# A change to a kernel

A Trainium2 kernel in raw Bass. Each change is traced through the code before it is run; then its result is given, and at the end why.

## The inputs

From the reference program:

~~~python
kernel_name = 'mk_vit_tower_d1_tok_img1024_r4_2f1231'
~~~

The reference program's inputs, by name, type and shape:

~~~text
x: float32 [16, 3, 96, 96]
L0_tok_W: float32 [256, 768]
L0_tok_b: float32 [256]
L0_tok_cls_token: float32 [1, 1, 256]
L0_tok_pos_embedding: float32 [1, 37, 256]
L0_attn_Wq: float32 [256, 1024]
L0_attn_Wk: float32 [256, 512]
L0_attn_Wv: float32 [256, 512]
L0_attn_Wo: float32 [1024, 256]
L0_ffn_shared_up: float32 [2, 128, 256]
L0_ffn_shared_down: float32 [2, 256, 128]
L0_ffn_routed_up: float32 [16, 128, 256]
L0_ffn_routed_down: float32 [16, 256, 128]
L0_ffn_router_w: float32 [16, 256]
~~~

## The kernel

This version passes the check below. Parts that the changes do not touch are left out, as marked.

~~~python
from contextlib import ExitStack
import concourse.bass as bass
from concourse import mybir
F32 = mybir.dt.float32
F32R = mybir.dt.float32r
BF16 = mybir.dt.bfloat16
ALU = mybir.AluOpType
ACT = mybir.ActivationFunctionType
AX_X = mybir.AxisListType.X
P = 128
IMAGES, PATCHES, TOKENS = 16, 36, 37
HALVES = 2
HT = IMAGES // HALVES * TOKENS
T = IMAGES * TOKENS
GROUPS = (3, 3, 2)
TILES = HALVES * len(GROUPS)
TN = [g * TOKENS for g in GROUPS] * HALVES
T0 = [sum(TN[:i]) for i in range(TILES)]
TMAX = max(TN)
HID = 256
KH = HID // P
KP = 3 * 16 * 16 // P
D = 128
NH, NKV = 8, 4
ROPED = NH + NKV
QUAD = 4
NSHARED, NROUTED, TOPK = 2, 16, 4
NEXP = NSHARED + NROUTED
EXPW = KH * P + HID
EARLY = NEXP // 2
SPLIT_RING = 4
ACT_RING = 3
SPLITS = 3
PADS = 4
MASKED = -1.0e30
EPS = 1e-5
QKV = (NH + 2 * NKV) * D
CHUNK = 512
SCALE = float(D) ** -0.5
def build(nc, xT, wpT, aux_w, aux_sel, w_qkv, w_o, w_ffn, w_r, cos_t, sin_t, ident_in, mask_in, sel_in, out):
    outer = ExitStack()
    with outer:
        def sb(name, shape, dt=F32, scope=outer):
            return scope.enter_context(nc.sbuf_tensor(name, shape, dt))
        def sem(name):
            return outer.enter_context(nc.semaphore(name))
# ... lines 47 to 91 left out
        wqkv_sb = sb("wqkv_sb", [P, KH, QKV], F32, att)
# ... lines 93 to 106 left out
        yT = sb("yT", [P, KH, T], F32, ffn)
        ffn.close()
        bank = [outer.enter_context(nc.psum_tensor(f"bank{n}", [P, CHUNK], F32)) for n in range(8)]
# ... lines 110 to 113 left out
        l_qkv = [sem(f"l_qkv{c}") for c in range(QKV // CHUNK)]
# ... lines 115 to 136 left out
        hnT_kept = sem("hnT_kept")
        hi_made = sem("hi_made")
        lo_made = sem("lo_made")
# ... lines 140 to 145 left out
        v_kept = sem("v_kept")
# ... lines 147 to 154 left out
        pT_kept = sem("pT_kept")
        pv_made = sem("pv_made")
        pv_kept = sem("pv_kept")
# ... lines 158 to 176 left out
        exp_lo_made = sem("exp_lo_made")
# ... lines 178 to 183 left out
        y_made = sem("y_made")
        yT_kept = sem("yT_kept")
        y_turned = sem("y_turned")
        out_made = sem("out_made")
        def raw_expert(e):
            return ffn_a[:, e, :] if e < EARLY else ffn_b[:, e - EARLY, :]
        EXPERT_LOADS = [(0, 3), (3, 6), (6, 9), (9, 12), (12, 15), (15, 18)]
        ROPE_ORDER = [0, 8, 1, 2, 9, 3, 4, 10, 5, 6, 11, 7]
        def rope_unit(n):
            return n // ROPED, ROPE_ORDER[n % ROPED]
# ... lines 194 to 199 left out
        def rows(i):
            return slice(T0[i], T0[i] + TN[i])
        def half(b):
            return slice(b * HT, (b + 1) * HT)
        def quad(buf, i, c):
            return buf[0:TN[i], i % 2, QUAD * c:QUAD * c + QUAD, 0:TN[i]]
        def quad_bank(n, i):
            return bank[n][0:TN[i], 0:QUAD * TN[i]].rearrange("p (h t) -> p h t", h=QUAD)
        def per_head(buf, i, c):
            return buf[0:TN[i], i, QUAD * c:QUAD * c + QUAD].unsqueeze(2).broadcast_to([TN[i], QUAD, TN[i]])
        NU = NEXP * HALVES
        def gated_before(u):
            return max(0, u - NSHARED * HALVES)
        block = outer.enter_context(nc.Block())
        @block.sync
        def _(sp):
            for b in range(HALVES):
                for k in range(2):
                    ks = slice(k * KP // 2, (k + 1) * KP // 2)
                    if b == 0:
                        sp.dma_start(wp_sb[:, ks, :], wpT[:, ks, :]).then_inc(l_wp[k], 16)
                    sp.dma_start(x_sb[:, b, ks, :], xT[:, b, ks, :]).then_inc(l_x[b][k], 16)
            for c in (0, 2, 1, 3):
                cs = slice(c * CHUNK, (c + 1) * CHUNK)
                sp.dma_start(wqkv_sb[:, :, cs], w_qkv[:, c, :, :]).then_inc(l_qkv[c], 16)
            sp.dma_start(wo_sb[:], w_o).then_inc(l_wo, 16)
            for n, (a, z) in enumerate(EXPERT_LOADS):
                if a == EARLY:
                    sp.wait_ge(qk_made, HALVES * ROPED)
                    sp.wait_ge(v_made, TILES)
                dst = ffn_a[:, a:z, :] if a < EARLY else ffn_b[:, a - EARLY:z - EARLY, :]
                sp.dma_start(dst, w_ffn[:, a:z, :]).then_inc(l_ffn[n], 16)
            for i in range(TILES):
                sp.wait_ge(out_made, i + 1)
                sp.dma_start(out[rows(i), :], h[0:TN[i], i, :]).then_inc(s_out, 16)
            sp.wait_ge(s_out, 16 * TILES)
        @block.gpsimd
        def _(pool):
            for n, c in enumerate((0, 2, 1, 3)):
                cs = slice(c * CHUNK, (c + 1) * CHUNK)
                pool.wait_ge(l_qkv[c], 16)
                pool.wait_ge(qkv_hi_made, n + 1)
                nc.gpsimd.tensor_tensor(wqkv_lo[:, :, cs], wqkv_sb[:, :, cs], wqkv_hi[:, :, cs].bitcast(F32),
                                        ALU.subtract).then_inc(qkv_lo_made, 1)
            def sine(n):
                if n == 0:
                    pool.wait_ge(l_rope, 32)
                pool.wait_ge(qk_swapped, n + 1)
                nc.gpsimd.tensor_tensor(swapped[:, n % 3, :], swapped[:, n % 3, :], sin_sb[:],
                                        ALU.mult).then_inc(qk_sin, 1)
            def normalise(i):
                for c in range(2):
                    pool.wait_ge(sc_inv, 2 * i + c + 1)
                    pool.wait_ge(sc_exp, 2 * i + c + 1)
                    nc.gpsimd.tensor_tensor(quad(probs, i, c), quad(probs, i, c), per_head(sinv, i, c),
                                            ALU.mult).then_inc(sc_norm, 1)
            def low_parts(e):
                load = [n for n, (a, z) in enumerate(EXPERT_LOADS) if a <= e < z][0]
                pool.wait_ge(l_ffn[load], 16)
                pool.wait_ge(exp_hi_made, e + 1)
                nc.gpsimd.tensor_tensor(exp_lo[:, e % SPLIT_RING, :], raw_expert(e),
                                        exp_hi[:, e % SPLIT_RING, :].bitcast(F32),
                                        ALU.subtract).then_inc(exp_lo_made, 1)
            for n in range(ROPED):
                sine(n)
            for k in range(3):
                for n in range(ROPED + 4 * k, ROPED + 4 * k + 2):
                    sine(n)
                normalise(k)
                for n in range(ROPED + 4 * k + 2, ROPED + 4 * k + 4):
                    sine(n)
            for i in range(3, TILES):
                normalise(i)
            for e in range(NEXP):
                low_parts(e)
        @block.scalar
        def _(act_e):
            act_e.dma_start(auxw_sb[:], aux_w).then_inc(l_aux, 16)
            act_e.dma_start(auxs_sb[:], aux_sel).then_inc(l_aux, 16)
            act_e.dma_start(ident[:], ident_in).then_inc(l_const, 16)
# ... lines 280 to 284 left out
            def keep_tokens(i):
                act_e.wait_ge(tok_made, i + 1)
                nc.scalar.activation(h[0:TN[i], i, :], bank[i % 2][0:TN[i], 0:HID], ACT.Copy).then_inc(h_kept, 1)
            def inv_std(n):
                r = slice(0, TN[n % TILES])
                act_e.wait_ge(vare_made, n + 1)
                nc.scalar.activation(lnv[r, n:n + 1], vare[r, n:n + 1], ACT.Ln).then_inc(ln_made, 1)
                act_e.wait_ge(ln_made, n + 1)
                nc.scalar.activation(y0[r, n:n + 1], lnv[r, n:n + 1], ACT.Exp, scale=-0.5).then_inc(y0_made, 1)
            def keep_turned(n):
                i = n % TILES
                act_e.wait_ge(hnT_turned, n + 1)
                if n >= TILES:
                    act_e.wait_ge(lo_made, i + 1)
                src = bank[(2 if n < TILES else 4) + i % 2][:, 0:KH * TN[i]].rearrange("p (k t) -> p k t", k=KH)
                nc.scalar.activation(hnT[:, :, rows(i)], src, ACT.Copy).then_inc(hnT_kept, 1)
            def swap(n):
                act_e.wait_ge(qk_made, n + 1)
                if n >= 3:
                    act_e.wait_ge(qk_roped, n - 2)
                ps = bank[rope_bank(n)]
                nc.scalar.activation(swapped[0:64, n % 3, :], ps[64:128, 0:HT], ACT.Copy)
                nc.scalar.activation(swapped[64:128, n % 3, :], ps[0:64, 0:HT], ACT.Copy).then_inc(qk_swapped, 1)
            def keep_v(i):
                act_e.wait_ge(v_made, i + 1)
                nc.scalar.activation(v_sb[0:TN[i], i, :], bank[i % 2][0:TN[i], :], ACT.Copy).then_inc(v_kept, 1)
            def exps(i, c):
                act_e.wait_ge(sc_less, 2 * i + c + 1)
                nc.scalar.activation(quad(probs, i, c), quad(probs, i, c), ACT.Exp, scale=SCALE).then_inc(sc_exp, 1)
            def keep_pT(i):
                for c in range(2):
                    act_e.wait_ge(pT_turned, 2 * i + c + 1)
                    if i >= 2:
                        act_e.wait_ge(pv_made, 2 * (i - 2) + c + 1)
                    nc.scalar.activation(quad(probsT, i, c), quad_bank(6 + c, i), ACT.Copy).then_inc(pT_kept, 1)
            def keep_pv(i):
                for c in range(2):
                    act_e.wait_ge(pv_made, 2 * i + c + 1)
                    src = bank[c][:, 0:QUAD * TN[i]].rearrange("p (h t) -> p h t", h=QUAD)
                    nc.scalar.activation(heads_out[:, QUAD * c:QUAD * c + QUAD, rows(i)], src,
                                         ACT.Copy).then_inc(pv_kept, 1)
            def gelu(u):
                e, b = divmod(u, HALVES)
                act_e.wait_ge(up_made, u + 1)
                if u >= ACT_RING:
                    act_e.wait_ge(act_lo_made, u - ACT_RING + 1)
                nc.scalar.activation(act[:, u % ACT_RING, :], bank[u % 2][:, 0:HT], ACT.Gelu).then_inc(act_made, 1)
            def act_high(u):
                r = u % ACT_RING
                if u < NSHARED * HALVES:
                    act_e.wait_ge(act_made, u + 1)
                else:
                    act_e.wait_ge(act_gated, gated_before(u) + 1)
                if u >= ACT_RING:
                    act_e.wait_ge(y_made, u - ACT_RING + 1)
                nc.scalar.activation(act_hi[:, r, :], act[:, r, :], ACT.Copy).then_inc(act_hi_made, 1)
            act_e.preload_act_table_set("natural_log_exp_and_others")
            for i in range(TILES):
                keep_tokens(i)
                inv_std(i)
                if i:
                    keep_turned(i - 1)
            keep_turned(TILES - 1)
            for n in range(ROPED):
                swap(n)
            for i in range(TILES):
                keep_v(i)
            for k in range(3):
                if k:
                    keep_pT(k - 1)
                    exps(k, 0)
                    keep_pv(k - 1)
                    exps(k, 1)
                for n in range(4):
                    swap(ROPED + 4 * k + n)
                    if k == 0 and n < 2:
                        exps(k, n)
            exps(3, 0)
            exps(3, 1)
            keep_pT(2)
            keep_pv(2)
            inv_std(TILES)
            exps(4, 0)
            exps(4, 1)
            keep_pT(3)
            keep_pv(3)
            inv_std(TILES + 1)
            keep_turned(TILES)
            inv_std(TILES + 2)
            exps(5, 0)
            exps(5, 1)
            keep_pT(4)
            keep_pv(4)
            keep_turned(TILES + 1)
            inv_std(TILES + 3)
            keep_turned(TILES + 2)
            keep_pT(5)
            keep_pv(5)
            inv_std(TILES + 4)
            keep_turned(TILES + 3)
            inv_std(TILES + 5)
            keep_turned(TILES + 4)
            keep_turned(TILES + 5)
            act_e.wait_ge(r_less, 1)
            nc.scalar.activation(rexp[:, :, 0:NROUTED], rlog[:], ACT.Exp).then_inc(r_exp, 1)
            for u in range(NU):
                gelu(u)
                if u:
                    act_high(u - 1)
            act_high(NU - 1)
            for m in range(KH):
                act_e.wait_ge(y_made, NU - 1)
                nc.scalar.activation(yT[:, m, half(0)], bank[4 + m][:, 0:HT], ACT.Copy).then_inc(yT_kept, 1)
            act_e.wait_ge(y_made, NU)
            nc.scalar.activation(yT[:, 0, half(1)], bank[6][:, 0:HT], ACT.Copy).then_inc(yT_kept, 1)
            nc.scalar.activation(yT[:, 1, half(1)], bank[7][:, 0:HT], ACT.Copy).then_inc(yT_kept, 1)
        @block.vector
        def _(dve):
            def qkv_high(n, c):
                cs = slice(c * CHUNK, (c + 1) * CHUNK)
                dve.wait_ge(l_qkv[c], 16)
                nc.vector.tensor_copy(wqkv_hi[:, :, cs], wqkv_sb[:, :, cs]).then_inc(qkv_hi_made, 1)
            def norm_stats(n):
                i = n % TILES
                r = slice(0, TN[i])
                if n < TILES:
                    dve.wait_ge(h_kept, n + 1)
                else:
                    dve.wait_ge(h_added, i + 1)
                nc.vector.bn_stats(stats[r, n, :], h[r, i, :]).then_inc(stats_made, 1)
                dve.wait_ge(stats_made, n + 1)
                nc.vector.bn_aggr(mv[r, n, :], stats[r, n, :]).then_inc(mv_made, 1)
                dve.wait_ge(mv_made, n + 1)
                nc.vector.tensor_scalar(vare[r, n:n + 1], mv[r, n, 1:2], EPS, None, ALU.add).then_inc(vare_made, 1)
            def norm_apply(n):
                i = n % TILES
                r = slice(0, TN[i])
                dve.wait_ge(y0_made, n + 1)
                nc.vector.tensor_tensor(y0y0[r, n:n + 1], y0[r, n:n + 1], y0[r, n:n + 1],
                                        ALU.mult).then_inc(yy_made, 1)
                dve.wait_ge(yy_made, n + 1)
                nc.vector.tensor_scalar(vyy[r, n:n + 1], y0y0[r, n:n + 1], vare[r, n:n + 1], -0.5,
                                        ALU.mult, ALU.mult).then_inc(vyy_made, 1)
                dve.wait_ge(vyy_made, n + 1)
                nc.vector.scalar_tensor_tensor(out=rstd[r, n:n + 1], in0=vyy[r, n:n + 1], scalar=1.5,
                                               in1=y0[r, n:n + 1], op0=ALU.add, op1=ALU.mult).then_inc(rstd_made, 1)
                dve.wait_ge(rstd_made, n + 1)
                if n >= 2:
                    dve.wait_ge(hnT_turned, n - 1)
                nc.vector.tensor_scalar(hn[r, n % 2, :], h[r, i, :], mv[r, n, 0:1], rstd[r, n:n + 1],
                                        ALU.subtract, ALU.mult).then_inc(hn_made, 1)
            def split(n):
                i = n % TILES
                dve.wait_ge(hnT_kept, n + 1)
                if n >= TILES:
                    dve.wait_ge(qk_made, HALVES * ROPED)
                    dve.wait_ge(v_made, TILES)
                nc.vector.tensor_copy(hnT_hi[:, :, rows(i)], hnT[:, :, rows(i)]).then_inc(hi_made, 1)
                dve.wait_ge(hi_made, n + 1)
                nc.vector.tensor_tensor(hnT_lo[:, :, rows(i)], hnT[:, :, rows(i)],
                                        hnT_hi[:, :, rows(i)].bitcast(F32), ALU.subtract).then_inc(lo_made, 1)
            def cosine(n):
                b, head = rope_unit(n)
                if n == 0:
                    dve.wait_ge(l_rope, 32)
                dve.wait_ge(qk_swapped, n + 1)
                nc.vector.tensor_tensor(qk[:, head, half(b)], bank[rope_bank(n)][:, 0:HT], cos_sb[:],
                                        ALU.mult).then_inc(qk_cos, 1)
            def rope_add(n):
                b, head = rope_unit(n)
                dve.wait_ge(qk_cos, n + 1)
                dve.wait_ge(qk_sin, n + 1)
                nc.vector.tensor_tensor(qk[:, head, half(b)], qk[:, head, half(b)], swapped[:, n % 3, :],
                                        ALU.add).then_inc(qk_roped, 1)
            def less_max(i):
                for c in range(2):
                    dve.wait_ge(sc_made, 2 * i + c + 1)
                    nc.vector.tensor_reduce(smax[0:TN[i], i, QUAD * c:QUAD * c + QUAD], quad_bank(2 + c, i),
                                            AX_X, ALU.max).then_inc(sc_max, 1)
                for c in range(2):
                    dve.wait_ge(sc_max, 2 * i + c + 1)
                    if i >= 2:
                        dve.wait_ge(pT_turned, 2 * (i - 2) + c + 1)
                    nc.vector.tensor_tensor(quad(probs, i, c), quad_bank(2 + c, i), per_head(smax, i, c),
                                            ALU.subtract).then_inc(sc_less, 1)
            def inv_sum(i):
                for c in range(2):
                    dve.wait_ge(sc_exp, 2 * i + c + 1)
                    nc.vector.tensor_reduce(ssum[0:TN[i], i, QUAD * c:QUAD * c + QUAD], quad(probs, i, c),
                                            AX_X, ALU.add).then_inc(sc_sum, 1)
                for c in range(2):
                    dve.wait_ge(sc_sum, 2 * i + c + 1)
                    nc.vector.reciprocal(sinv[0:TN[i], i, QUAD * c:QUAD * c + QUAD],
                                         ssum[0:TN[i], i, QUAD * c:QUAD * c + QUAD]).then_inc(sc_inv, 1)
            def add_residual(i):
                dve.wait_ge(wo_made, i + 1)
                r = slice(0, TN[i])
                nc.vector.tensor_tensor(h[r, i, :], bank[4 + i % 2][r, 0:HID], h[r, i, :],
                                        ALU.add).then_inc(h_added, 1)
            def high_parts(e):
                load = [n for n, (a, z) in enumerate(EXPERT_LOADS) if a <= e < z][0]
                dve.wait_ge(l_ffn[load], 16)
                if e == 0:
                    dve.wait_ge(qk_made, HALVES * ROPED)
                    dve.wait_ge(v_made, TILES)
                if e >= SPLIT_RING:
                    dve.wait_ge(y_made, HALVES * (e - SPLIT_RING + 1))
                nc.vector.tensor_copy(exp_hi[:, e % SPLIT_RING, :], raw_expert(e)).then_inc(exp_hi_made, 1)
            def gates():
                logits = bank[2][0:TMAX, 0:TILES * NROUTED].rearrange("p (i r) -> p i r", i=TILES)
                spread = [TMAX, TILES, NROUTED]
                dve.wait_ge(rl_made, TILES)
                nc.vector.tensor_reduce(rmax[:], logits, AX_X, ALU.max).then_inc(r_max, 1)
                nc.vector.memset(rexp[:, :, NROUTED:], -1.0).then_inc(r_pads, 1)
                dve.wait_ge(r_max, 1)
                nc.vector.tensor_tensor(rlog[:], logits, rmax[:].unsqueeze(2).broadcast_to(spread),
                                        ALU.subtract).then_inc(r_less, 1)
                dve.wait_ge(r_exp, 1)
                dve.wait_ge(r_pads, 1)
                nc.vector.tensor_reduce(rsum[:], rexp[:, :, 0:NROUTED], AX_X, ALU.add).then_inc(r_sum, 1)
                for i in range(TILES):
                    nc.vector.max(rtop[:, i, :], rexp[:, i, :]).then_inc(r_top, 1)
                dve.wait_ge(r_sum, 1)
                nc.vector.reciprocal(rinv[:], rsum[:]).then_inc(r_inv, 1)
                dve.wait_ge(r_top, TILES)
                nc.vector.memset(rtop[:, :, TOPK:], -1.0).then_inc(r_topped, 1)
                dve.wait_ge(r_topped, 1)
                for i in range(TILES):
                    nc.vector.match_replace(rrest[:, i, :], rtop[:, i, :], rexp[:, i, :], 0.0).then_inc(r_rest, 1)
                dve.wait_ge(r_rest, TILES)
                nc.vector.tensor_tensor(rlog[:], rexp[:, :, 0:NROUTED], rrest[:, :, 0:NROUTED],
                                        ALU.subtract).then_inc(r_kept, 1)
                dve.wait_ge(r_kept, 1)
                dve.wait_ge(r_inv, 1)
                nc.vector.tensor_tensor(gate[:, 0], rlog[:], rinv[:].unsqueeze(2).broadcast_to(spread),
                                        ALU.mult).then_inc(r_gate, 1)
                dve.wait_ge(r_gate, 1)
                for s in range(SPLITS):
                    if s:
                        nc.vector.tensor_tensor(gate[:, s], gate[:, s - 1], gparts[:, :, s - 1, :],
                                                ALU.subtract).then_inc(g_part, 1)
                        dve.wait_ge(g_part, 2 * s)
                    nc.vector.tensor_copy(gparts[:, :, s, :], gate[:, s]).then_inc(g_part, 1)
                    dve.wait_ge(g_part, 2 * s + 1)
            def keep_gates():
                dve.wait_ge(g_turned, TILES)
                turned = bank[3][:].bitcast(BF16)
                for i in range(TILES):
                    nc.vector.tensor_copy(gpartsT[:, rows(i)],
                                          turned[0:SPLITS * NROUTED, i * P:i * P + TN[i]]).then_inc(g_kept, 1)
            def gated(u):
                dve.wait_ge(act_made, u + 1)
                dve.wait_ge(gb_made, gated_before(u) + 1)
                nc.vector.tensor_tensor(act[:, u % ACT_RING, :], act[:, u % ACT_RING, :],
                                        bank[2 + u % 2][:, 0:HT], ALU.mult).then_inc(act_gated, 1)
            def act_low(u):
                r = u % ACT_RING
                dve.wait_ge(act_hi_made, u + 1)
                nc.vector.tensor_tensor(act_lo[:, r, :], act[:, r, :], act_hi[:, r, :].bitcast(F32),
                                        ALU.subtract).then_inc(act_lo_made, 1)
# ... lines 545 to 549 left out
                norm_stats(i)
                if i:
                    split(i - 1)
                norm_apply(i)
                if i < 4:
                    qkv_high(i, (0, 2, 1, 3)[i])
            split(TILES - 1)
            for n in range(ROPED):
                cosine(n)
                if n:
                    rope_add(n - 1)
            rope_add(ROPED - 1)
            for k in range(3):
                less_max(k)
                cosine(ROPED + 4 * k)
                cosine(ROPED + 4 * k + 1)
                rope_add(ROPED + 4 * k)
                inv_sum(k)
                cosine(ROPED + 4 * k + 2)
                rope_add(ROPED + 4 * k + 1)
                cosine(ROPED + 4 * k + 3)
                rope_add(ROPED + 4 * k + 2)
                rope_add(ROPED + 4 * k + 3)
            less_max(3)
            inv_sum(3)
            add_residual(0)
            norm_stats(TILES)
            less_max(4)
            inv_sum(4)
            norm_apply(TILES)
            add_residual(1)
            norm_stats(TILES + 1)
            norm_apply(TILES + 1)
            split(TILES)
            add_residual(2)
            norm_stats(TILES + 2)
            less_max(5)
            inv_sum(5)
            norm_apply(TILES + 2)
            split(TILES + 1)
            add_residual(3)
            norm_stats(TILES + 3)
            split(TILES + 2)
            norm_apply(TILES + 3)
            add_residual(4)
            norm_stats(TILES + 4)
            split(TILES + 3)
            norm_apply(TILES + 4)
            dve.wait_ge(sc_less, 2 * TILES)
            nc.vector.memset(bank[2][0:TMAX, 0:TILES * NROUTED], 0.0).then_inc(rl_zeroed, 1)
            add_residual(5)
            norm_stats(TILES + 5)
            split(TILES + 4)
            norm_apply(TILES + 5)
            for e in range(2):
                high_parts(e)
            split(TILES + 5)
            gates()
            for u in range(NU):
                if u == NSHARED * HALVES:
                    keep_gates()
                if u >= NSHARED * HALVES:
                    gated(u)
                if u:
                    act_low(u - 1)
                if u % HALVES == 0 and u // HALVES + 2 < NEXP:
                    high_parts(u // HALVES + 2)
            act_low(NU - 1)
            for i in range(TILES):
                dve.wait_ge(y_turned, i + 1)
# ... lines 620 to 623 left out
        def _(pe):
            def tokens(i):
# ... lines 626 to 636 left out
                if i == 0:
                    pe.wait_ge(l_aux, 32)
                nc.tensor.matmul(ps, auxs_sb[:, rows(i)], auxw_sb[:], start=False, stop=True).then_inc(tok_made, 1)
            def turn_norm(n):
                i = n % TILES
                if n == 0:
                    pe.wait_ge(l_const, 48)
                pe.wait_ge(hn_made, n + 1)
                if n < TILES:
                    if n >= 2:
                        pe.wait_ge(hnT_kept, n - 1)
                    ps = bank[2 + i % 2]
                else:
                    ps = bank[4 + i % 2]
                for k in range(KH):
                    last = nc.tensor.transpose(ps[:, k * TN[i]:(k + 1) * TN[i]],
                                               hn[0:TN[i], n % 2, k * P:(k + 1) * P], ident[0:TN[i], 0:TN[i]])
                last.then_inc(hnT_turned, 1)
            def three(ps, pairs):
                for n, (a_hi, a_lo, b_hi, b_lo) in enumerate(pairs):
# ... lines 657 to 659 left out
                return last
            def project(n):
                b, head = rope_unit(n)
                if n == 0:
                    pe.wait_ge(lo_made, TILES // 2)
                if n == ROPED:
                    pe.wait_ge(lo_made, TILES)
                if n < ROPED:
                    pe.wait_ge(qkv_lo_made, (1, 3, 2)[head // 4])
                before = rope_before(n)
                if before is not None:
                    pe.wait_ge(qk_cos, before + 1)
                cs = slice(head * D, (head + 1) * D)
                three(bank[rope_bank(n)][:, 0:HT],
                      [(wqkv_hi[:, k, cs], wqkv_lo[:, k, cs], hnT_hi[:, k, half(b)], hnT_lo[:, k, half(b)])
                       for k in range(KH)]).then_inc(qk_made, 1)
            def values(i):
                pe.wait_ge(lo_made, TILES)
                pe.wait_ge(qkv_lo_made, 4)
                if i >= 2:
                    pe.wait_ge(v_kept, i - 1)
                else:
                    pe.wait_ge(h_kept, TILES)
                vs = slice(ROPED * D, QKV)
                three(bank[i % 2][0:TN[i], :],
                      [(hnT_hi[:, k, rows(i)], hnT_lo[:, k, rows(i)], wqkv_hi[:, k, vs], wqkv_lo[:, k, vs])
                       for k in range(KH)]).then_inc(v_made, 1)
            def scores(i):
                b = i // len(GROUPS)
                pe.wait_ge(qk_roped, ROPED * (b + 1))
                if i == 0:
                    pe.wait_ge(c_mask, 1)
                    pe.wait_ge(c_identb, 1)
                    pe.wait_ge(hnT_kept, TILES)
                for c in range(2):
                    if i:
                        pe.wait_ge(sc_less, 2 * (i - 1) + c + 1)
                    nc.tensor.matmul(quad_bank(2 + c, i), ident_b[0:TN[i], 0:TN[i]],
                                     mask_b[0:TN[i], :, 0:TN[i]], start=True, stop=False, skip_group_check=True)
                    for j in range(QUAD):
                        hd = QUAD * c + j
                        last = nc.tensor.matmul(bank[2 + c][0:TN[i], j * TN[i]:(j + 1) * TN[i]],
                                                qk[:, hd, rows(i)], qk[:, NH + hd * NKV // NH, rows(i)],
                                                start=False, stop=(j == QUAD - 1), skip_group_check=True)
                    last.then_inc(sc_made, 1)
            def turn_probs(i):
                for c in range(2):
                    pe.wait_ge(sc_norm, 2 * i + c + 1)
                    if i:
                        pe.wait_ge(pT_kept, 2 * (i - 1) + c + 1)
                    else:
                        pe.wait_ge(qk_cos, ROPED)
                    for j in range(QUAD):
                        last = nc.tensor.transpose(bank[6 + c][0:TN[i], j * TN[i]:(j + 1) * TN[i]],
                                                   probs[0:TN[i], i % 2, QUAD * c + j, 0:TN[i]],
                                                   ident[0:TN[i], 0:TN[i]])
                    last.then_inc(pT_turned, 1)
            def attend(i):
                for c in range(2):
                    pe.wait_ge(pT_kept, 2 * i + c + 1)
                    if i:
                        pe.wait_ge(pv_kept, 2 * (i - 1) + c + 1)
                    else:
                        pe.wait_ge(v_kept, TILES)
                    for j in range(2):
                        kv = 2 * c + j
                        last = nc.tensor.matmul(
                            bank[c][:, 2 * j * TN[i]:2 * (j + 1) * TN[i]].rearrange("p (h t) -> p h t", h=2),
                            v_sb[0:TN[i], i, kv * D:(kv + 1) * D],
                            probsT[0:TN[i], i % 2, 2 * kv:2 * kv + 2, 0:TN[i]], start=True, stop=True)
                    last.then_inc(pv_made, 1)
            def project_out(i):
                pe.wait_ge(pv_kept, 2 * (i + 1))
                if i == 0:
                    pe.wait_ge(l_wo, 16)
                    pe.wait_ge(qk_cos, HALVES * ROPED)
                if i >= 2:
                    pe.wait_ge(hnT_kept, TILES + i - 1)
                for k in range(NH):
                    last = nc.tensor.matmul(bank[4 + i % 2][0:TN[i], 0:HID], heads_out[:, k, rows(i)], wo_sb[:, k, :],
                                            start=(k == 0), stop=(k == NH - 1))
                last.then_inc(wo_made, 1)
            def route(i):
                if i == 0:
                    pe.wait_ge(l_wr, 16)
                    pe.wait_ge(rl_zeroed, 1)
                pe.wait_ge(hnT_kept, TILES + i + 1)
                for k in range(KH):
                    last = nc.tensor.matmul(bank[2][0:TN[i], i * NROUTED:(i + 1) * NROUTED], hnT[:, k, rows(i)],
                                            wr_sb[:, k, :], start=(k == 0), stop=(k == KH - 1))
                last.then_inc(rl_made, 1)
            def turn_gates():
                pe.wait_ge(g_part, 2 * SPLITS - 1)
                turned = bank[3][:].bitcast(BF16)
                for i in range(TILES):
                    nc.tensor.transpose(turned[0:SPLITS * NROUTED, i * P:i * P + TN[i]],
                                        gparts[0:TN[i], i].rearrange("p s r -> p (s r)"),
                                        ident_b[0:TN[i], 0:TN[i]]).then_inc(g_turned, 1)
            def up(u):
                e, b = divmod(u, HALVES)
                s = e % SPLIT_RING
                if b == 0:
                    pe.wait_ge(exp_lo_made, e + 1)
                pe.wait_ge(lo_made, TILES + (b + 1) * TILES // 2)
                if u >= 2:
                    pe.wait_ge(act_made, u - 1)
                else:
                    pe.wait_ge(pv_kept, 2 * TILES)
                three(bank[u % 2][:, 0:HT],
                      [(exp_hi[:, s, k * P:(k + 1) * P], exp_lo[:, s, k * P:(k + 1) * P],
                        hnT_hi[:, k, half(b)], hnT_lo[:, k, half(b)]) for k in range(KH)]).then_inc(up_made, 1)
                if e >= NSHARED:
                    if u == NSHARED * HALVES:
                        pe.wait_ge(g_kept, TILES)
                        pe.wait_ge(c_sel, 1)
                    if gated_before(u) >= 2:
                        pe.wait_ge(act_gated, gated_before(u) - 1)
                    nc.tensor.matmul(bank[2 + u % 2][:, 0:HT], sel_b[:, e - NSHARED, :], gpartsT[:, half(b)],
                                     start=True, stop=True).then_inc(gb_made, 1)
            def down(u):
                e, b = divmod(u, HALVES)
                s, r = e % SPLIT_RING, u % ACT_RING
                if u == 0:
                    pe.wait_ge(hnT_kept, 2 * TILES)
                pe.wait_ge(act_lo_made, u + 1)
                for m in range(KH):
                    ws = slice(KH * P + m * P, KH * P + (m + 1) * P)
                    for n, (w, a) in enumerate(((exp_hi, act_hi), (exp_hi, act_lo), (exp_lo, act_hi))):
                        last = nc.tensor.matmul(bank[4 + 2 * b + m][:, 0:HT], w[:, s, ws], a[:, r, :],
                                                start=(e == 0 and n == 0), stop=(e == NEXP - 1 and n == 2))
                last.then_inc(y_made, 1)
            def turn_back(i):
                b = i // len(GROUPS)
                pe.wait_ge(yT_kept, KH * (b + 1))
                if i < 4:
                    pe.wait_ge(act_made, NU)
                    pe.wait_ge(act_gated, NROUTED * HALVES)
                else:
                    pe.wait_ge(out_made, i - 3)
                for m in range(KH):
                    last = nc.tensor.transpose(bank[i % 4][0:TN[i], m * P:(m + 1) * P], yT[:, m, rows(i)], ident[:])
                last.then_inc(y_turned, 1)
            for i in range(TILES):
                tokens(i)
                if i:
                    turn_norm(i - 1)
            turn_norm(TILES - 1)
            for n in range(ROPED):
                project(n)
            for i in range(TILES):
                values(i)
            for k in range(3):
                scores(k)
                if k:
                    turn_probs(k - 1)
                    attend(k - 1)
                for n in range(ROPED + 4 * k, ROPED + 4 * k + 4):
                    project(n)
            scores(3)
            turn_probs(2)
            attend(2)
            project_out(0)
            project_out(1)
            scores(4)
            turn_norm(TILES)
            turn_probs(3)
            attend(3)
            project_out(2)
            turn_norm(TILES + 1)
            scores(5)
            turn_probs(4)
            attend(4)
            project_out(3)
            turn_norm(TILES + 2)
            turn_probs(5)
            attend(5)
            project_out(4)
            turn_norm(TILES + 3)
            project_out(5)
            turn_norm(TILES + 4)
            turn_norm(TILES + 5)
            for i in range(TILES):
                route(i)
            LAG = 2
            for u in range(NU + LAG):
                if u < NU:
                    if u == NSHARED * HALVES:
                        turn_gates()
                    up(u)
                if u >= LAG:
                    down(u - LAG)
            for i in range(TILES):
                turn_back(i)
def kernel(x, L0_tok_W, L0_tok_b, L0_tok_cls_token, L0_tok_pos_embedding, L0_attn_Wq, L0_attn_Wk, L0_attn_Wv,
           L0_attn_Wo, L0_ffn_shared_up, L0_ffn_shared_down, L0_ffn_routed_up, L0_ffn_routed_down,
           L0_ffn_router_w):
    import numpy as np
# ... lines 857 to 871 left out
    aux_sel = np.tile(one, (1, IMAGES))
    w_qkv = np.concatenate([np.asarray(L0_attn_Wq), np.asarray(L0_attn_Wk), np.asarray(L0_attn_Wv)], axis=1)
    w_qkv = w_qkv.reshape(KH, P, QKV // CHUNK, CHUNK).transpose(1, 2, 0, 3)
# ... lines 875 to 884 left out
    cos_t = np.tile(np.cos(emb), (1, IMAGES // HALVES))
    sin_t = np.tile(np.sin(emb) * sign, (1, IMAGES // HALVES))
# ... lines 887 to 889 left out
    sel = np.tile(np.eye(NROUTED), (SPLITS, 1))
# ... lines 891 to 897 left out
    args = [nc.dram_tensor(name, a.shape, mybir.dt.from_np(a.dtype), kind="ExternalInput").ap()
            for name, a in arrays.items()]
    out = nc.dram_tensor("out", (T, HID), F32, kind="ExternalOutput").ap()
# ... lines 901 to 904 left out
~~~

## The check

Each version is built for the chip and then run in the instruction-level simulator with its race detector on. The run must end, and the outputs must be finite and agree with the reference within bounds. A version can fail by a data race, a semaphore race, a deadlock, NaN or inf, wrong values, a read of memory that it has not written, or a refusal by the build. The simulator fills memory that was never written with NaN and refuses most reads of bytes that still belong to an earlier tile. The race detector takes semaphore waits and drains, with what follows from them, as order. Queue order serves between TensorE's matmuls and transposes, except in the row-tile case below; on another engine it does not order a compute instruction's write after an earlier compute instruction's read, whatever the distance. It also counts as data races, when nothing orders them, two engines on one PSUM bank and 32-partition quadrant, reads included; two matmuls from different row tiles of one tiling mode into one bank and quadrant; and two Pool instructions in which different Q7 cores both read or both write the same 16 partitions, the cores being counted from each operand's start partition. A wait on an engine's compute instruction covers its earlier compute instructions. Most reads of SBUF or PSUM bytes last written under another tensor's name are refused, padding included.

## Change 1, to the kernel above

~~~diff
--- before.py
+++ after.py
@@ -207,21 +207,31 @@
             return bank[n][0:TN[i], 0:QUAD * TN[i]].rearrange("p (h t) -> p h t", h=QUAD)
         def per_head(buf, i, c):
             return buf[0:TN[i], i, QUAD * c:QUAD * c + QUAD].unsqueeze(2).broadcast_to([TN[i], QUAD, TN[i]])
-        NU = NEXP * HALVES
+        UNITS = [(e, b) for b in range(HALVES) for e in range(NSHARED)]
+        UNITS += [(e, b) for e in range(NSHARED, NEXP) for b in range(HALVES)]
+        NU = len(UNITS)
         def gated_before(u):
             return max(0, u - NSHARED * HALVES)
+        def units_until(e):
+            return max(u for u, (x, _) in enumerate(UNITS) if x == e) + 1
+        def y_bank(b, m):
+            return bank[(6, 4)[b] + m]
         block = outer.enter_context(nc.Block())
         @block.sync
         def _(sp):
+            def load_projection(c):
+                cs = slice(c * CHUNK, (c + 1) * CHUNK)
+                sp.dma_start(wqkv_sb[:, :, cs], w_qkv[:, c, :, :]).then_inc(l_qkv[c], 16)
             for b in range(HALVES):
                 for k in range(2):
                     ks = slice(k * KP // 2, (k + 1) * KP // 2)
                     if b == 0:
                         sp.dma_start(wp_sb[:, ks, :], wpT[:, ks, :]).then_inc(l_wp[k], 16)
                     sp.dma_start(x_sb[:, b, ks, :], xT[:, b, ks, :]).then_inc(l_x[b][k], 16)
-            for c in (0, 2, 1, 3):
-                cs = slice(c * CHUNK, (c + 1) * CHUNK)
-                sp.dma_start(wqkv_sb[:, :, cs], w_qkv[:, c, :, :]).then_inc(l_qkv[c], 16)
+                if b == 0:
+                    load_projection(0)
+            for c in (2, 1, 3):
+                load_projection(c)
             sp.dma_start(wo_sb[:], w_o).then_inc(l_wo, 16)
             for n, (a, z) in enumerate(EXPERT_LOADS):
                 if a == EARLY:
@@ -260,17 +270,17 @@
                 nc.gpsimd.tensor_tensor(exp_lo[:, e % SPLIT_RING, :], raw_expert(e),
                                         exp_hi[:, e % SPLIT_RING, :].bitcast(F32),
                                         ALU.subtract).then_inc(exp_lo_made, 1)
-            for n in range(ROPED):
+            for n in range(2 * ROPED):
                 sine(n)
-            for k in range(3):
-                for n in range(ROPED + 4 * k, ROPED + 4 * k + 2):
-                    sine(n)
-                normalise(k)
-                for n in range(ROPED + 4 * k + 2, ROPED + 4 * k + 4):
-                    sine(n)
-            for i in range(3, TILES):
+                if n == ROPED + 2:
+                    normalise(0)
+                if n == ROPED + 8:
+                    normalise(1)
+            for i in range(2, TILES):
                 normalise(i)
-            for e in range(NEXP):
+                if i in (2, 3):
+                    low_parts(i - 2)
+            for e in range(2, NEXP):
                 low_parts(e)
         @block.scalar
         def _(act_e):
@@ -324,7 +334,6 @@
                     nc.scalar.activation(heads_out[:, QUAD * c:QUAD * c + QUAD, rows(i)], src,
                                          ACT.Copy).then_inc(pv_kept, 1)
             def gelu(u):
-                e, b = divmod(u, HALVES)
                 act_e.wait_ge(up_made, u + 1)
                 if u >= ACT_RING:
                     act_e.wait_ge(act_lo_made, u - ACT_RING + 1)
@@ -344,60 +353,53 @@
                 inv_std(i)
                 if i:
                     keep_turned(i - 1)
-            keep_turned(TILES - 1)
             for n in range(ROPED):
                 swap(n)
-            for i in range(TILES):
+                if n == 2:
+                    keep_turned(TILES - 1)
+            for i in range(3):
                 keep_v(i)
-            for k in range(3):
-                if k:
-                    keep_pT(k - 1)
-                    exps(k, 0)
-                    keep_pv(k - 1)
-                    exps(k, 1)
-                for n in range(4):
-                    swap(ROPED + 4 * k + n)
-                    if k == 0 and n < 2:
-                        exps(k, n)
-            exps(3, 0)
-            exps(3, 1)
-            keep_pT(2)
-            keep_pv(2)
-            inv_std(TILES)
-            exps(4, 0)
-            exps(4, 1)
-            keep_pT(3)
-            keep_pv(3)
-            inv_std(TILES + 1)
-            keep_turned(TILES)
-            inv_std(TILES + 2)
-            exps(5, 0)
-            exps(5, 1)
-            keep_pT(4)
-            keep_pv(4)
-            keep_turned(TILES + 1)
-            inv_std(TILES + 3)
-            keep_turned(TILES + 2)
-            keep_pT(5)
-            keep_pv(5)
-            inv_std(TILES + 4)
-            keep_turned(TILES + 3)
-            inv_std(TILES + 5)
-            keep_turned(TILES + 4)
-            keep_turned(TILES + 5)
+            for n in range(6):
+                swap(ROPED + n)
+                if n < 2:
+                    exps(0, n)
+            keep_pT(0)
+            for n in range(6, ROPED):
+                swap(ROPED + n)
+                if n < 8:
+                    exps(1, n - 6)
+            keep_pv(0)
+            for i in range(3, TILES):
+                keep_v(i)
+            for i in range(1, TILES):
+                keep_pT(i)
+                if i + 1 < TILES:
+                    exps(i + 1, 0)
+                    exps(i + 1, 1)
+                keep_pv(i)
+                inv_std(TILES + i - 1)
+                if i >= 2:
+                    keep_turned(TILES + i - 2)
+            inv_std(2 * TILES - 1)
+            keep_turned(2 * TILES - 2)
+            gelu(0)
+            gelu(1)
+            keep_turned(2 * TILES - 1)
+            act_high(0)
+            act_high(1)
             act_e.wait_ge(r_less, 1)
             nc.scalar.activation(rexp[:, :, 0:NROUTED], rlog[:], ACT.Exp).then_inc(r_exp, 1)
-            for u in range(NU):
+            for u in range(2, NU):
                 gelu(u)
-                if u:
+                if u > 2:
                     act_high(u - 1)
             act_high(NU - 1)
             for m in range(KH):
                 act_e.wait_ge(y_made, NU - 1)
-                nc.scalar.activation(yT[:, m, half(0)], bank[4 + m][:, 0:HT], ACT.Copy).then_inc(yT_kept, 1)
+                nc.scalar.activation(yT[:, m, half(0)], y_bank(0, m)[:, 0:HT], ACT.Copy).then_inc(yT_kept, 1)
             act_e.wait_ge(y_made, NU)
-            nc.scalar.activation(yT[:, 0, half(1)], bank[6][:, 0:HT], ACT.Copy).then_inc(yT_kept, 1)
-            nc.scalar.activation(yT[:, 1, half(1)], bank[7][:, 0:HT], ACT.Copy).then_inc(yT_kept, 1)
+            for m in range(KH):
+                nc.scalar.activation(yT[:, m, half(1)], y_bank(1, m)[:, 0:HT], ACT.Copy).then_inc(yT_kept, 1)
         @block.vector
         def _(dve):
             def qkv_high(n, c):
@@ -488,7 +490,7 @@
                     dve.wait_ge(qk_made, HALVES * ROPED)
                     dve.wait_ge(v_made, TILES)
                 if e >= SPLIT_RING:
-                    dve.wait_ge(y_made, HALVES * (e - SPLIT_RING + 1))
+                    dve.wait_ge(y_made, units_until(e - SPLIT_RING))
                 nc.vector.tensor_copy(exp_hi[:, e % SPLIT_RING, :], raw_expert(e)).then_inc(exp_hi_made, 1)
             def gates():
                 logits = bank[2][0:TMAX, 0:TILES * NROUTED].rearrange("p (i r) -> p i r", i=TILES)
@@ -553,64 +555,55 @@
                 norm_apply(i)
                 if i < 4:
                     qkv_high(i, (0, 2, 1, 3)[i])
-            split(TILES - 1)
             for n in range(ROPED):
                 cosine(n)
                 if n:
                     rope_add(n - 1)
+                if n == 2:
+                    split(TILES - 1)
             rope_add(ROPED - 1)
-            for k in range(3):
-                less_max(k)
-                cosine(ROPED + 4 * k)
-                cosine(ROPED + 4 * k + 1)
-                rope_add(ROPED + 4 * k)
-                inv_sum(k)
-                cosine(ROPED + 4 * k + 2)
-                rope_add(ROPED + 4 * k + 1)
-                cosine(ROPED + 4 * k + 3)
-                rope_add(ROPED + 4 * k + 2)
-                rope_add(ROPED + 4 * k + 3)
-            less_max(3)
-            inv_sum(3)
-            add_residual(0)
-            norm_stats(TILES)
-            less_max(4)
-            inv_sum(4)
-            norm_apply(TILES)
-            add_residual(1)
-            norm_stats(TILES + 1)
-            norm_apply(TILES + 1)
-            split(TILES)
-            add_residual(2)
-            norm_stats(TILES + 2)
-            less_max(5)
-            inv_sum(5)
-            norm_apply(TILES + 2)
-            split(TILES + 1)
-            add_residual(3)
-            norm_stats(TILES + 3)
-            split(TILES + 2)
-            norm_apply(TILES + 3)
-            add_residual(4)
-            norm_stats(TILES + 4)
-            split(TILES + 3)
-            norm_apply(TILES + 4)
+            less_max(0)
+            for n in range(ROPED, 2 * ROPED):
+                cosine(n)
+                if n > ROPED:
+                    rope_add(n - 1)
+                if n == ROPED + 1:
+                    inv_sum(0)
+                if n == ROPED + 5:
+                    less_max(1)
+                if n == ROPED + 7:
+                    inv_sum(1)
+            rope_add(2 * ROPED - 1)
+            less_max(2)
+            for i in range(1, TILES):
+                if i + 1 < TILES:
+                    inv_sum(i + 1)
+                add_residual(i - 1)
+                norm_stats(TILES + i - 1)
+                if i in (1, 2):
+                    high_parts(i - 1)
+                if i + 2 < TILES:
+                    less_max(i + 2)
+                norm_apply(TILES + i - 1)
+                if i >= 2:
+                    split(TILES + i - 2)
             dve.wait_ge(sc_less, 2 * TILES)
             nc.vector.memset(bank[2][0:TMAX, 0:TILES * NROUTED], 0.0).then_inc(rl_zeroed, 1)
-            add_residual(5)
-            norm_stats(TILES + 5)
-            split(TILES + 4)
-            norm_apply(TILES + 5)
-            for e in range(2):
-                high_parts(e)
-            split(TILES + 5)
+            add_residual(TILES - 1)
+            norm_stats(2 * TILES - 1)
+            split(2 * TILES - 2)
+            norm_apply(2 * TILES - 1)
+            high_parts(2)
+            split(2 * TILES - 1)
+            act_low(0)
+            act_low(1)
             gates()
-            for u in range(NU):
+            for u in range(2, NU):
                 if u == NSHARED * HALVES:
                     keep_gates()
                 if u >= NSHARED * HALVES:
                     gated(u)
-                if u:
+                if u > 2:
                     act_low(u - 1)
                 if u % HALVES == 0 and u // HALVES + 2 < NEXP:
                     high_parts(u // HALVES + 2)
@@ -674,12 +667,14 @@
                       [(wqkv_hi[:, k, cs], wqkv_lo[:, k, cs], hnT_hi[:, k, half(b)], hnT_lo[:, k, half(b)])
                        for k in range(KH)]).then_inc(qk_made, 1)
             def values(i):
-                pe.wait_ge(lo_made, TILES)
+                pe.wait_ge(lo_made, i + 1)
                 pe.wait_ge(qkv_lo_made, 4)
                 if i >= 2:
                     pe.wait_ge(v_kept, i - 1)
                 else:
                     pe.wait_ge(h_kept, TILES)
+                if i == 3:
+                    pe.wait_ge(pv_kept, 2)
                 vs = slice(ROPED * D, QKV)
                 three(bank[i % 2][0:TN[i], :],
                       [(hnT_hi[:, k, rows(i)], hnT_lo[:, k, rows(i)], wqkv_hi[:, k, vs], wqkv_lo[:, k, vs])
@@ -719,8 +714,8 @@
                     pe.wait_ge(pT_kept, 2 * i + c + 1)
                     if i:
                         pe.wait_ge(pv_kept, 2 * (i - 1) + c + 1)
-                    else:
-                        pe.wait_ge(v_kept, TILES)
+                    if i < 2:
+                        pe.wait_ge(v_kept, (3, TILES)[i])
                     for j in range(2):
                         kv = 2 * c + j
                         last = nc.tensor.matmul(
@@ -756,10 +751,9 @@
                                         gparts[0:TN[i], i].rearrange("p s r -> p (s r)"),
                                         ident_b[0:TN[i], 0:TN[i]]).then_inc(g_turned, 1)
             def up(u):
-                e, b = divmod(u, HALVES)
+                e, b = UNITS[u]
                 s = e % SPLIT_RING
-                if b == 0:
-                    pe.wait_ge(exp_lo_made, e + 1)
+                pe.wait_ge(exp_lo_made, e + 1)
                 pe.wait_ge(lo_made, TILES + (b + 1) * TILES // 2)
                 if u >= 2:
                     pe.wait_ge(act_made, u - 1)
@@ -777,15 +771,18 @@
                     nc.tensor.matmul(bank[2 + u % 2][:, 0:HT], sel_b[:, e - NSHARED, :], gpartsT[:, half(b)],
                                      start=True, stop=True).then_inc(gb_made, 1)
             def down(u):
-                e, b = divmod(u, HALVES)
+                e, b = UNITS[u]
                 s, r = e % SPLIT_RING, u % ACT_RING
-                if u == 0:
-                    pe.wait_ge(hnT_kept, 2 * TILES)
+                if e == 0:
+                    if b == 0:
+                        pe.wait_ge(pT_kept, 2 * TILES)
+                    else:
+                        pe.wait_ge(hnT_kept, 2 * TILES)
                 pe.wait_ge(act_lo_made, u + 1)
                 for m in range(KH):
                     ws = slice(KH * P + m * P, KH * P + (m + 1) * P)
                     for n, (w, a) in enumerate(((exp_hi, act_hi), (exp_hi, act_lo), (exp_lo, act_hi))):
-                        last = nc.tensor.matmul(bank[4 + 2 * b + m][:, 0:HT], w[:, s, ws], a[:, r, :],
+                        last = nc.tensor.matmul(y_bank(b, m)[:, 0:HT], w[:, s, ws], a[:, r, :],
                                                 start=(e == 0 and n == 0), stop=(e == NEXP - 1 and n == 2))
                 last.then_inc(y_made, 1)
             def turn_back(i):
@@ -803,51 +800,46 @@
                 tokens(i)
                 if i:
                     turn_norm(i - 1)
-            turn_norm(TILES - 1)
             for n in range(ROPED):
                 project(n)
-            for i in range(TILES):
+                if n == 2:
+                    turn_norm(TILES - 1)
+            for i in range(3):
                 values(i)
-            for k in range(3):
-                scores(k)
-                if k:
-                    turn_probs(k - 1)
-                    attend(k - 1)
-                for n in range(ROPED + 4 * k, ROPED + 4 * k + 4):
-                    project(n)
-            scores(3)
-            turn_probs(2)
-            attend(2)
-            project_out(0)
-            project_out(1)
-            scores(4)
-            turn_norm(TILES)
-            turn_probs(3)
-            attend(3)
-            project_out(2)
-            turn_norm(TILES + 1)
-            scores(5)
-            turn_probs(4)
-            attend(4)
-            project_out(3)
-            turn_norm(TILES + 2)
-            turn_probs(5)
-            attend(5)
-            project_out(4)
-            turn_norm(TILES + 3)
-            project_out(5)
-            turn_norm(TILES + 4)
-            turn_norm(TILES + 5)
-            for i in range(TILES):
-                route(i)
+            scores(0)
+            for n in range(6):
+                project(ROPED + n)
+            scores(1)
+            turn_probs(0)
+            for n in range(6, ROPED):
+                project(ROPED + n)
+            attend(0)
+            for i in range(3, TILES):
+                values(i)
+            scores(2)
+            for i in range(1, TILES):
+                turn_probs(i)
+                project_out(i - 1)
+                attend(i)
+                if i >= 2:
+                    turn_norm(TILES + i - 2)
+                if i + 2 < TILES:
+                    scores(i + 2)
+            project_out(TILES - 1)
+            turn_norm(2 * TILES - 2)
+            up(0)
+            up(1)
+            turn_norm(2 * TILES - 1)
             LAG = 2
-            for u in range(NU + LAG):
+            for u in range(LAG, NU + LAG):
+                if u == LAG:
+                    for i in range(TILES):
+                        route(i)
                 if u < NU:
                     if u == NSHARED * HALVES:
                         turn_gates()
                     up(u)
-                if u >= LAG:
-                    down(u - LAG)
+                down(u - LAG)
             for i in range(TILES):
                 turn_back(i)
 def kernel(x, L0_tok_W, L0_tok_b, L0_tok_cls_token, L0_tok_pos_embedding, L0_attn_Wq, L0_attn_Wk, L0_attn_Wv,
~~~

### Trace

1. Hunks in order.
 - Helpers: `UNITS`, `units_until`, `y_bank` (banks 6,7 for b=0, banks 4,5 for b=1).
 - SP: the `l_qkv[0]` load moves between the halves of x.
 - Pool: `normalise(0)` and `normalise(1)` fall after sines 14 and 20; `low_parts(0)` and `low_parts(1)` follow `normalise(2)` and `normalise(3)`.
 - ACT: new order; `gelu(0)`, `gelu(1)` and their high parts come before the router exp; yT is read through `y_bank`.
 - DVE: `high_parts` waits on `units_until`; new order; `act_low(0)` and `act_low(1)` come before `gates`.
 - PE: `values`, `attend`, `up` and `down` waits change; new order; routes fall between `up(1)` and `up(2)`.
 - No tensor is added or resized.

2. Unit numbers. `UNITS` = (0,0),(1,0),(0,1),(1,1),(2,0),(2,1),…,(17,0),(17,1), so NU=36. From u=4 the list equals the old divmod, and `gated_before(4)`=0, as before. `units_until(0)`=3, (1)=4, (2)=6. `high_parts(4)` overwrites slot 0 once y_made is 3, that is after down(0), down(1), down(2); the last reader of expert 0 is down(2). `high_parts(5)` waits for 4, after down(3) has read expert 1. Both are exact. `low_parts(e)` follows through exp_hi_made.

3. Does `down` meet live data in its new banks? down(0) goes to banks 6,7, last used by `turn_probs(5)` and read by `keep_pT(5)`; `pe.wait_ge(pT_kept, 2 * TILES)` closes that. down(2), (0,1), goes to banks 4,5, last read by `keep_turned(10)` and `keep_turned(11)`; `hnT_kept` 12 closes it. The add_residual reads there precede hn_made, on which turn_norm waits. down(0) and down(2) carry start; e=1 accumulates in the same banks, where no other group is open. At the end half 0 is copied from 6,7 at y_made 35 while down(35) writes 4,5: separate banks.

4. Banks 0 and 1 in the split `values`. values(0..2) write 0,1,0, with values(2) behind v_kept 1. attend(0) writes both after v_kept 3, so all three are evacuated. values(3) writes bank 1 after pv_kept 2, and values(4) writes bank 0 behind that same wait in PE order. values(5) waits for v_kept 4. attend(1) waits for v_kept 6. Every reuse has a wait. `lo_made, i + 1` covers exactly the tile that values(i) reads; v_made 6 is still the last one.

5. turn_norm(5) now sits after project(2). It writes bank 3 after hnT_kept 4, and scores(0) takes banks 2,3 after hnT_kept 6. ACT runs keep_turned(5) after swap(2), and DVE runs split(5) after cosine(2). project(0..11) reads half 0, which lo_made 3 covers; project(12) waits for lo_made 6. The definition of `rope_bank` and the rest of `rope_before` are left out. The printed waits (turn_probs(0) on qk_cos 12, project_out(0) on qk_cos 24) fit a second half that keeps off banks 6,7.

6. Deadlock in the second rope half? PE runs scores(0), project 12..17, scores(1), turn_probs(0), project 18..23. DVE runs less_max(0), then cosine(12), cosine(13), rope_add(12), inv_sum(0). ACT runs swap(12), exps(0,0), swap(13), exps(0,1), so inv_sum(0) is met. Pool's normalise(0) comes after sine(14); swap(14) needs qk_roped 12, already there. scores(1) needs sc_less 1,2 from less_max(0). less_max(1) comes after rope_add(16) and needs only scores(1). swap(18) comes after keep_pT(0), which needs turn_probs(0), which needs normalise(0): all earlier. normalise(1) after sine(20) needs inv_sum(1) after rope_add(18), and exps(1,1) after swap(19): no cycle.

7. Main loop, i=1. PE: turn_probs(1), project_out(0) on pv_kept 2, attend(1), scores(3). DVE: inv_sum(2), add_residual(0), norm_stats(6), high_parts(0), less_max(3), norm_apply(6). ACT: keep_pT(1), exps(2), keep_pv(1), inv_std(6). Pool: normalise(2), low_parts(0). scores(3) needs sc_less 5 and 6 from less_max(2), which precedes the loop.
 i=2. turn_probs(2) is met by normalise(2); project_out(1) needs pv_kept 4; turn_norm(6) needs norm_apply(6); scores(4) follows, and less_max(4) waits for it. ACT's exps(3) needs less_max(3), already done. keep_turned(6) feeds split(6).
 i=3. project_out(2) reuses bank 4 after hnT_kept 7, which is keep_turned(6) from i=2.
 i=5. add_residual(4), norm_apply(10), split(9) have their producers in place. project_out(5) needs hnT_kept 10, which is keep_turned(9).

8. Could ACT's early `gelu` lock? It sits before keep_turned(11). up(0) and up(1) need exp_lo_made 1 and 2, pv_kept 12 and lo_made 9, which is split(8) at i=4; none needs turn_norm(11). After them turn_norm(11) runs, then keep_turned(11), act_high(0), act_high(1). DVE's split(11) meets hnT_kept 12, then act_low(0) and act_low(1), then gates. Routes need hnT_kept 12 and rl_zeroed, both earlier. gates needs r_exp, which ACT issues after act_high(1), on r_less. The loop opens.

9. Rings of three. gelu(3) waits for act_lo_made 1 and act_high(3) for y_made 1. DVE issues act_low(2) at u=3, act_low(3) at u=4; none is lost or doubled, since 0 and 1 precede gates. At u=4 PE runs turn_gates and up(4); up(4) waits for g_kept 6, which follows act_low(2), which follows act_high(2), issued after gelu(3). high_parts(4) then waits for down(2), issued after up(4); its act_lo_made 3 is already met. high_parts(5) at u=6 waits for down(3), fed by act_low(3).

10. Early `high_parts(0)`: may exp_hi or exp_lo share bytes with attention tensors? The allocation lines are left out. The function itself waits at e==0 for `qk_made` 24 and `v_made` 6, the last readers of the projection weights, and experts 1 and 2 follow on the same queue. Bytes shared with a tensor still live in attention cannot be excluded from the printed lines, nor are they shown; this remains the main uncertainty.

11. Same-engine write after read. split(n) for n>=6 overwrites hnT_hi that split(n-6) read: hnT_kept came after ACT waited for lo_made. The hn slots wait for hnT_turned n-1. The bank 2 memset waits for sc_less 12. On probs, less_max(i) waits for pT_turned of i-2. Pool operands still start at partition 0, so each core keeps its 16 partitions. The Trainium skill's PSUM page makes sharing by bank and quadrant the hazard; steps 3 to 5 gave each handover a semaphore.

12. The router Exp after Gelu needs another activation table. The Trainium skill's ScalarE page says a load is normally put before every activation that needs one, so only time is at stake.

13. Weighing: no cycle, stale slot or unguarded bank was found. The riskiest new access is the early write of exp_hi and exp_lo during attention; `dve.wait_ge(qk_made, HALVES * ROPED)` with `v_made` closes it for the projection weights. The next is attend(0) between values(2) and values(3), closed by `(3, TILES)[i]` and `pv_kept, 2`. The forecast is that the version will pass.

Verdict before the run: it passes the check (chance of passing: 82 in 100).

### Result

The version passed the check.

## Why change 1 passed

A near version deadlocked:

~~~text
DeadlockException: Deadlock detected!
simulate(): machine quiescent with 13 timeline(s) still parked — deadlock:
  Core 0: PE waits for DVE, DVE waits for PE.
  Core 0: PE is stuck at I-1713 (EventSemaphore, just before kernel.py:690): qk_roped (Sem146) is 11 and must be >= 12. DVE I-938 (TensorTensor, kernel.py:459) would add 1, but comes 6 instructions after I-927, where DVE is stuck; 12 more instructions would add to it.
  Core 0: DVE is stuck at I-927 (TensorReduce, kernel.py:464): sc_made (Sem149) is 0 and must be >= 1. PE I-1719 (Matmult, kernel.py:694) would add 1, but comes 6 instructions after I-1713, where PE is stuck; 11 more instructions would add to it.
[cut]
~~~

From that version to this one:

~~~diff
--- before.py
+++ after.py
@@ -562,8 +562,10 @@
                 if n == 2:
                     split(TILES - 1)
+            rope_add(ROPED - 1)
             less_max(0)
             for n in range(ROPED, 2 * ROPED):
                 cosine(n)
-                rope_add(n - 1)
+                if n > ROPED:
+                    rope_add(n - 1)
                 if n == ROPED + 1:
                     inv_sum(0)
~~~

The easiest place to break is the hand-over from the first rope half to `scores(0)`. PE waits there with `pe.wait_ge(qk_roped, ROPED * (b + 1))`, which is 12 for b=0, and `less_max(0)` on DVE waits for sc_made 1, which `scores(0)` raises. DVE runs its instructions in issue order, so all twelve adds of heads 0 to 11 must be issued before `less_max(0)`. The first loop issues `rope_add(0)` to `rope_add(10)`; the line `rope_add(ROPED - 1)` in front of `less_max(0)` supplies the twelfth.

The near version lacks that line. Its `rope_add(n - 1)` at n=12 would add head unit 11, but only after `less_max(0)` and `cosine(12)`. Its message fits exactly: qk_roped "is 11 and must be >= 12", the missing increment is I-938, a TensorTensor 6 instructions after the TensorReduce I-927 where DVE is stuck, and sc_made is 0. In the passing text `if n > ROPED:` merely keeps unit 11 from being added twice. The kernel before the change also had `rope_add(ROPED - 1)` ahead of its first `less_max(k)`.

The deciding rule, that a wait must not stand on a queue ahead of the increment it indirectly needs, comes from the code and the message.

The trace in hindsight. The forecast was right. Step 6 decided it: it walked DVE, PE, ACT and Pool through the second rope half, and its "swap(14) needs qk_roped 12, already there" holds because `rope_add(ROPED - 1)` precedes `less_max(0)`. It never set the qk_roped 12 wait of `scores(0)` against that line, the very spot where the near version locked, and step 13 named other accesses as the riskiest. Step 5 rested on the left-out `rope_bank` and step 10 on left-out allocation lines; for this check the pass settles both doubts, though it proves nothing about the chip.

To carry over. When a software pipeline is reordered so that a consumer's reduction comes between two loops with a one-step lag, count the increments issued on that queue before the reduction against the wait of the matmul that feeds it, the lagging last one included.
